# A change to a kernel

A Trainium2 kernel in raw Bass. Each change is traced through the code before it is run; then its result is given, and at the end why.

## The inputs

From the reference program:

~~~python
kernel_name = 'mk_conv_seq_d2_conv_nchw256_r4_4a30dc'
~~~

The reference program's inputs, by name, type and shape:

~~~text
x: float32 [8, 64, 32, 32]
L0_conv_ln1_scale: float32 [64]
L0_conv_ln1_bias: float32 [64]
L0_conv_w_qkv: float32 [64, 192]
L0_conv_b_qkv: float32 [192]
L0_conv_w_proj: float32 [64, 64]
L0_conv_b_proj: float32 [64]
L0_conv_rel_bias_table: float32 [225, 8]
L0_conv_ln2_scale: float32 [64]
L0_conv_ln2_bias: float32 [64]
L0_conv_w_mlp1: float32 [64, 256]
L0_conv_b_mlp1: float32 [256]
L0_conv_w_mlp2: float32 [256, 64]
L0_conv_b_mlp2: float32 [64]
L1_conv_pw1_w: float32 [64, 64]
L1_conv_pw1_b: float32 [64]
L1_conv_fc1_w: float32 [128, 64]
L1_conv_fc1_b: float32 [128]
L1_conv_fc2_w: float32 [64, 128]
L1_conv_fc2_b: float32 [64]
L1_conv_off_w: float32 [6, 64]
L1_conv_off_b: float32 [6]
L1_conv_dw3: float32 [64, 1, 3, 3]
L1_conv_dw5: float32 [64, 1, 5, 5]
L1_conv_dw7: float32 [64, 1, 7, 7]
L1_conv_pw_w: float32 [64, 192]
L1_conv_pw_b: float32 [64]
~~~

## The kernel

This version passes the check below. Parts that the changes do not touch are left out, as marked.

~~~python
import numpy as np
import concourse.bass as bass
from concourse import mybir
from contextlib import ExitStack
B, C, H, W = 8, 64, 32, 32
WS, NH, HD = 8, 8, 8
NB4 = B // 2
PIX = H * W
COLS = NB4 * PIX
G = 512
NG = COLS // G
NW = G // (WS * WS)
T = WS * WS
HIDDEN = 4 * C
KS = C // 2
KERNELS = (3, 5, 7)
TAP = 7
PAD = TAP // 2
PATCH = WS * (2 * WS - 1)
PW = W + 2 * PAD
PIMG = PW * (H + 2 * PAD)
SHIFTS = 128 // KS
NKT = (TAP + 1) // SHIFTS * TAP
SIMG = PW * (PIMG // PW - (SHIFTS - 1))
NTAP = NKT * 2
GATES = ((0, NB4 // 2), (NB4 // 2, NB4 // 2))
EPS1 = 1e-5
SCALE = float(HD) ** -0.5
_p = np.arange(128)
_bh, _c = _p // C, _p % C
def _valid():
    v = np.zeros((128, len(KERNELS), NKT, 2), np.float32)
    for i, k in enumerate(KERNELS):
        o = (TAP - k) // 2
        for shift in range(SHIFTS):
            for t in range(NKT):
                for parity in range(2):
                    dy, dx = SHIFTS * (t // TAP) + shift - parity, t % TAP
                    if o <= dy < TAP - o and o <= dx < TAP - o:
                        v[shift * KS:(shift + 1) * KS, i, t, parity] = 1
    return v.reshape(128, -1)
_CONST = {
# ... lines 43 to 60 left out
NCONST = _n
_WEIGHTS = {"vec": 16, "proj_w": 128, "mlp2_w": 2 * C, "pw1_w": 128, "fc1_w": 2 * C, "fc2_w": C, "off_w": 6,
            "off_bias": 6, "fc2_bias": C, "fuse_w": 3 * C, "taps": 3 * NTAP}
_RAW = {"qkv": 3 * 128, "proj": 128, "mlp1": HIDDEN}
def _columns(sizes):
    at, n = {}, 0
    for name, size in sizes.items():
        at[name] = (n, n + size)
        n += size
    return at, n
_WAT, NWEIGHT = _columns(_WEIGHTS)
_RAT, NRAW = _columns(_RAW)
NFIRST = _AT["average"][1]
def _constants():
    return np.ascontiguousarray(np.concatenate([np.asarray(v, np.float32) for v in _CONST.values()], axis=1))
def conv_seq_kernel(nc, d, out):
    F32, F32R = mybir.dt.float32, mybir.dt.float32r
    ALU, ACT, AX = mybir.AluOpType, mybir.ActivationFunctionType, mybir.AxisListType
    ctx = ExitStack()
    with ctx:
        attention_memory = ExitStack()
        def sb(name, shape, dt=F32, stack=ctx):
            return stack.enter_context(nc.sbuf_tensor(name, shape, dt))
        def sem(name):
            return ctx.enter_context(nc.semaphore(name))
        consts = sb("consts", [128, NCONST])
        center_average = sb("center_average", [128, 2, 128], F32R)
        def const(name):
            a, b = _AT[name]
            return consts[:, a:b]
# ... lines 91 to 94 left out
        def weight(name):
            a, b = _WAT[name]
            return weights[:, a:b]
# ... lines 98 to 123 left out
        def at(name, shape, dt=F32):
            return sb(name, shape, dt, attention_memory)
        q_heads = at("q_heads", [128, 2, NW, NH, T], F32R)
        k_blocks = at("k_blocks", [128, 2, NW, 128], F32R)
# ... lines 128 to 136 left out
        attended, rstd2 = (at(n, [128, G]) for n in ("attended", "rstd2"))
# ... lines 138 to 160 left out
        def gate_memory(space, nb):
            n, a0, out = 2 * nb, 0, {}
            for name, shape in (("off_products", (n, 6)), ("greater", (n, C)), ("equal", (n, C)), ("diag", (n, C)),
                                ("score_rep", (SHIFTS, KS)), ("live", (3, n, NTAP)), ("score_row", (C,)), ("offset", (n, 6)),
                                ("gain", (n, 6)), ("shift", (n, 6)), ("pooled", (2, nb)), ("fc1_out", (n,)), ("score_col", (n,)), ("rank", (n,))):
                size = int(np.prod(shape))
                dims = " ".join("abc"[:len(shape)])
                out[name] = space[:, a0:a0 + size].rearrange(f"p ({dims}) -> p {dims}", **dict(zip("abc", shape)))
                a0 += size
            return out
        gates = (gate_memory(gate0_memory[:], GATES[0][1]), gate_memory(x1[:], GATES[1][1]))
        psum = ctx.enter_context(nc.psum_tensor("psum", [128, 8, 512], F32))
        NORM, MISC0, MISC1, MAX0, PROB0, PV = 0, 1, 2, 3, 5, 7
        S = {n: sem(n) for n in (
            "zeroed", "eps_set", "center_in", "consts_in", "x_first", "x_rest", "qkv_in", "raw_in", "weights_in", "rel_in",
            "pe_qkv_bias", "dv_qkv_bias", "qkv_ready", "pe_biases", "weights_ready", "dv_rel_high", "rel_ready", "dv_center", "dv_scaled", "dv_high",
            "x_high", "ac_x1", "po_pick", "x_low", "square_low", "x1_low", "square2_low", "dv_whole2", "dv_high2",
            "pe_xc", "pe_var", "pe_q", "pe_k", "pe_v", "pe_max", "pe_maxt", "pe_scores", "pe_pv", "pe_proj", "pe_xc2", "pe_var2",
            "ac_sq", "ac_log", "ac_rstd", "ac_q", "ac_q_high", "ac_k", "ac_v", "ac_probs", "ac_proj", "ac_sq2", "ac_log2", "ac_rstd2", "ac_log_sum", "ac_inv",
            "dv_normed", "dv_qb", "dv_kh", "ac_kb", "dv_kb", "dv_q_low", "po_qh", "dv_max", "dv_maxt", "dv_minus", "dv_inv", "dv_att", "dv_x1", "dv_normed2",
            "pe_mlp1", "pe_mlp2", "pe_pw1", "ac_gelu", "ac_mlp", "ac_relu", "dv_x2", "dv_hsum", "dv_rsum",
            "po_images",
            "gate_dve", "gate_pe", "gate_act", "po_product", "dv_product", "dv_whole", "ac_high", "ac_first_high", "first_low_weights",
            "low_weights",
            "shift_in0", "shift_in1", "pe_conv", "dv_result", "out_done")}
        HIDDEN0, MLP, PW1, GATE, CONV0 = 3, 1, (7, 2), 0, 3
        def x_view(g, s):
            base = g * G + s * (G // 2)
            return x[:, bass.ds(base, G // 2)].rearrange("p (a w b) -> p w a b", a=WS, b=WS)
        def stripe(t, s):
            return t[:, s * (G // 2):(s + 1) * (G // 2)].rearrange("p (w a b) -> p w a b", a=WS, b=WS)
        def image_rows(part, n, b4, half):
            img = images[:, part, bass.ds(b4, 1), :].rearrange("p b (y x) -> p (b y) x", x=PW)
            return img[:, PAD + half * 16:PAD + half * 16 + 16, PAD:PAD + W]
        def taps_window(w, m):
            o = (TAP - KERNELS[m]) // 2
            w = w.rearrange("p (h x) (r o) -> p h (x r) o", h=NKT // TAP, r=2)
            return w[:, :, 2 * o:2 * (TAP - o), :]
        def factors(b4, bh, m):
            o = (TAP - KERNELS[m]) // 2
            shape = [128, NKT // TAP, 2 * KERNELS[m], C]
            tap = tap_w[:, m, bass.ds(2 * b4 + bh, 1), :]
            tap = tap.rearrange("p b (h x) -> p (b h) x", h=NKT // TAP)[:, :, 2 * o:2 * (TAP - o)]
            return tap.unsqueeze(3).to_broadcast(shape), fuse_w[:, m, :].unsqueeze(1).unsqueeze(1).to_broadcast(shape)
        GATE_STEPS, GATE_PE, GATE_ACT = 19, 3, 4
        def max_banks(n):
            return (MAX0, MAX0 + 1, MISC0) + ((PROB0, PROB0 + 1) if isinstance(n, int) and n == 0 else ())
        def low_part(engine, whole, high, low):
            return engine.tensor_tensor(low, whole, high.bitcast(F32), ALU.subtract)
        def low_of_x(engine, n):
            for s in range(2):
                ins = low_part(engine, x_view(n, s), stripe(parts[:, 0, :], s), stripe(parts[:, 1, :], s))
            ins.then_inc(S["x_low"], 1)
        def low_of_x1(engine, c):
            engine.wait_ge(S["ac_x1"], c + 1)
            low_part(engine, x1[:, bass.ds(c * G, G)], parts[:, 0, :], parts[:, 1, :]).then_inc(S["x1_low"], 1)
        def low_of_square2(engine, c):
            engine.wait_ge(S["ac_sq2"], c + 1)
            low_part(engine, square2, parts[:, 0, :], parts[:, 1, :]).then_inc(S["square2_low"], 1)
        def low_of_square(engine):
            low_part(engine, square, parts[:, 0, :], parts[:, 1, :]).then_inc(S["square_low"], 1)
        block = ctx.enter_context(nc.Block())
        @block.sync
        def _(sp):
            def load_x(b4, columns, done):
                for bh in range(2):
                    sp.dma_start(x[bh * C:(bh + 1) * C, b4 * PIX + columns.start:b4 * PIX + columns.stop],
                                 d["x"][bh * NB4 + b4, :, columns]).then_inc(done, 16)
            load_x(0, slice(0, G), S["x_first"])
            sp.dma_start(consts[:, NFIRST:], d["consts"][:, NFIRST:]).then_inc(S["consts_in"], 16)
            side = 2 * WS - 1
            run = ((WS - 1) * side + WS) * NH
            for n, name in enumerate(("rel_flipped", "rel_table")):
                src = bass.AP(d[name].tensor, d[name].offset, [[side * NH, WS], [NH, WS], [1, run]])
                sp.dma_start(rel_raw[:, n, :, :].rearrange("p f h -> p (f h)")[:, 0:run], src).then_inc(S["rel_in"], 16)
            nqkv = _RAT["qkv"][1]
            sp.dma_start(raw[:, nqkv:], d["raw"][:, nqkv:]).then_inc(S["raw_in"], 16)
            load_x(0, slice(G, PIX), S["x_rest"])
            sp.dma_start(weights[:, _WAT["vec"][1]:], d["weights"][:, _WAT["vec"][1]:]).then_inc(S["weights_in"], 16)
            for b4 in range(1, NB4):
                load_x(b4, slice(0, PIX), S["x_rest"])
            def copy_images(b4, bh):
                sp.wait_ge(S["po_images"], NB4 + 2 * b4 + 2)
                for r in range(SHIFTS):
                    src = images[bh * C:bh * C + KS, :, bass.ds(b4, 1), r * PW:r * PW + SIMG].rearrange("p l b f -> p (l b) f")
                    sp.dma_start(shifted[r * KS:(r + 1) * KS, bh, :, :].bitcast(F32), src.bitcast(F32)).then_inc(S[f"shift_in{bh}"], 16)
            def store(b4, bh):
                sp.wait_ge(S["dv_result"], 2 * b4 + bh + 1)
                sp.dma_start(out[bass.ds(bh * NB4 + b4, 1), :, :].rearrange("b c f -> (b c) f"),
                             x2[bh * C:(bh + 1) * C, bass.ds(b4 * PIX, PIX)]).then_inc(S["out_done"], 16)
            copy_images(0, 0)
            copy_images(0, 1)
            with sp.Fori(0, NB4 - 1) as i:
                for bh in range(2):
                    sp.wait_ge(S["pe_conv"], 2 * i + bh + 1)
                    copy_images(i + 1, bh)
                    store(i, bh)
            for bh in range(2):
                store(NB4 - 1, bh)
            sp.wait_ge(S["out_done"], 16 * B)
        @block.gpsimd
        def _(pool):
            for t in (q_blocks[:].bitcast(F32), v_blocks[:], k_blocks[:].bitcast(F32), gaps[:]):
                pool.memset(t, 0.0).then_inc(S["zeroed"], 1)
            pool.memset(ones8[:], 1.0).then_inc(S["zeroed"], 1)
            def q_head(n, s, part):
                if part == 0:
                    if not (isinstance(n, int) and n == 0):
                        pool.wait_ge(S["pe_scores"], NW * (n - 1) + 2 * s + 2)
                    pool.wait_ge(S["ac_q_high"], n + 1)
                else:
                    pool.wait_ge(S["dv_q_low"], n + 1)
                shape = [128, NW // 4, NH, T]
                r = slice(s * NW // 4, (s + 1) * NW // 4)
                some = (q_high, q)[part][:].bitcast(F32).rearrange("p (w t) -> p w t", t=T)[:, r]
                ins = pool.tensor_tensor(q_heads[:, part, r], some.unsqueeze(2).to_broadcast(shape),
                                         const("head_of_channel").unsqueeze(1).unsqueeze(3).to_broadcast(shape), ALU.mult)
                if part == 1:
                    ins.then_inc(S["po_qh"], 1)
            def step(g, nxt, prev):
                if nxt is not None:
                    pool.wait_ge(S["x_high"], nxt + 1)
                    low_of_x(pool, nxt)
                q_head(g, 2, 0)
                if nxt is not None:
                    pool.wait_ge(S["ac_sq"], nxt + 1)
                    low_of_square(pool)
                q_head(g, 2, 1)
                q_head(g, 3, 0)
                q_head(g, 3, 1)
                if prev is not None:
                    low_of_x1(pool, prev)
                if nxt is not None:
                    q_head(nxt, 0, 0)
                    q_head(nxt, 0, 1)
                if prev is not None:
                    low_of_square2(pool, prev)
                if nxt is not None:
                    q_head(nxt, 1, 0)
                    q_head(nxt, 1, 1)
            pool.wait_ge(S["consts_in"], 16)
            pool.tensor_tensor(pick[:], const("window_of_row").unsqueeze(2).to_broadcast([128, NW, 128]),
                               const("same_half").unsqueeze(1).to_broadcast([128, NW, 128]), ALU.mult).then_inc(S["po_pick"], 1)
            for s in range(2):
                q_head(0, s, 0)
                q_head(0, s, 1)
            step(0, 1, None)
            with pool.Fori(0, NG // 2 - 1) as i:
                step(2 * i + 1, 2 * i + 2, 2 * i)
                step(2 * i + 2, 2 * i + 3, 2 * i + 1)
            step(NG - 1, None, NG - 2)
            pool.wait_ge(S["pe_scores"], NW * NG)
            for b4 in range(NB4):
                for part in range(2):
                    ins = pool.memset(images[:, part, b4, :].bitcast(F32), 0.0)
                ins.then_inc(S["po_images"], 1)
            pool.wait_ge(S["pe_pv"], 2 * NG)
            pool.memset(ones, 1.0).then_inc(S["zeroed"], 1)
            def low_image(n, b4, half):
                pool.wait_ge(S["ac_relu"], n + 1)
                pool.tensor_tensor(image_rows(1, n, b4, half), relu_out[:, half, :].rearrange("p (y x) -> p y x", x=W),
                                   image_rows(0, n, b4, half).bitcast(F32), ALU.subtract).then_inc(S["po_images"], 1)
            def products(b4, bh):
                u = 2 * b4 + bh
                if u >= 2:
                    pool.wait_ge(S["low_weights"], u - 1)
                pool.tensor_tensor(taps_window(whole_w[:, bh], 2), *factors(b4, bh, 2), ALU.mult).then_inc(S["po_product"], 1)
                if u > 0:
                    pool.wait_ge(S["dv_whole"], u)
                pool.tensor_tensor(product3[:], *factors(b4, bh, 0), ALU.mult).then_inc(S["po_product"], 1)
            def low_weights(b4, bh):
                pool.wait_ge(S["ac_high"], 2 * b4 + bh + 1)
                pool.tensor_tensor(conv_w[bh][:, 1], whole_w[:, bh], conv_w[bh][:, 0].bitcast(F32), ALU.subtract
                                   ).then_inc(S["low_weights"], 1)
# ... lines 335 to 354 left out
        NBLOCKS, NZERO = 3, 6
        @block.scalar
        def _(act):
# ... lines 358 to 361 left out
            def load_tables(which):
                act.add_instruction(mybir.InstLoadActFuncSet(name=nc.get_next_instruction_name(),
                                                             engine=mybir.EngineType.Activation, act_func_set_id=which))
            LN_AND_EXP, GELU = 6, 10
            load_tables(LN_AND_EXP)
            def high_of_x(n):
                for s in range(2):
                    ins = act.copy(stripe(parts[:, 0, :], s), x_view(n, s))
                ins.then_inc(S["x_high"], 1)
            def square_of_centered(n):
                act.wait_ge(S["pe_xc"], n + 1)
                act.activation(parts[:, 0, :], psum[:, NORM, :], ACT.Square)
                act.activation(square, psum[:, NORM, :], ACT.Square).then_inc(S["ac_sq"], 1)
            def inverse_deviation(n):
                act.wait_ge(S["pe_var"], n + 1)
                act.activation(logvar, psum[:, MISC0, :], ACT.Ln, bias=eps[:, 0:1]).then_inc(S["ac_log"], 1)
                act.wait_ge(S["ac_log"], n + 1)
                act.activation(rstd[:], logvar, ACT.Exp, scale=-0.5).then_inc(S["ac_rstd"], 1)
            def evacuate_q_and_k(n):
                act.wait_ge(S["pe_q"], n + 1)
                if not (isinstance(n, int) and n == 0):
                    act.wait_ge(S["po_qh"], 4 * n)
                act.activation(q[:], psum[:, MISC0, :], ACT.Identity, bias=q_bias[:, 0:1], scale=SCALE).then_inc(S["ac_q"], 1)
                act.wait_ge(S["pe_k"], n + 1)
                act.activation(k[:], psum[:, MISC1, :], ACT.Identity, bias=qkv_bias[:, 1:2]).then_inc(S["ac_k"], 1)
                act.activation(q_high[:], psum[:, MISC0, :], ACT.Identity, bias=q_bias[:, 0:1], scale=SCALE).then_inc(S["ac_q_high"], 1)
            def k_block_high(n):
                if not (isinstance(n, int) and n == 0):
                    act.wait_ge(S["pe_scores"], NW * n)
                act.wait_ge(S["ac_k"], n + 1)
                for bh in range(2):
                    r = slice(bh * C, (bh + 1) * C)
                    ins = act.copy(k_blocks[r, 0, :, bh * T:(bh + 1) * T], k[r, :].rearrange("p (w t) -> p w t", t=T))
                ins.then_inc(S["ac_kb"], 1)
            def evacuate_v(n, par):
                act.wait_ge(S["pe_v"], n + 1)
                vb = v_blocks[:, par, :].rearrange("p (w two h e) -> p w two h e", two=2, h=NH, e=32)
                vp = psum[:, MAX0 + 1, :].rearrange("p (w b h e) -> p w b h e", b=2, h=NH, e=HD)
                for odd in range(2):
                    for bh in range(2):
                        act.copy(vb[bh * C:(bh + 1) * C, :, odd, :, bh * HD:(bh + 1) * HD],
                                 vp[odd * T:(odd + 1) * T, :, bh, :, :]).then_inc(S["ac_v"], 1)
            def exponentials(g, w):
                act.wait_ge(S["pe_scores"], NW * g + w + 1)
                act.activation(probs[:, w, :], psum[:, PROB0 + w % 2, :], ACT.Exp).then_inc(S["ac_probs"], 1)
            def evacuate_projection(c):
                act.wait_ge(S["pe_proj"], c + 1)
                act.activation(projected[:], psum[:, MISC1, :], ACT.Identity, bias=proj_bias[:, 0:1]).then_inc(S["ac_proj"], 1)
            def high_of_x1(c):
                act.wait_ge(S["dv_x1"], c + 1)
                act.copy(parts[:, 0, :], x1[:, bass.ds(c * G, G)]).then_inc(S["ac_x1"], 1)
            def square_of_centered2(c):
                act.wait_ge(S["pe_xc2"], c + 1)
                act.activation(parts[:, 0, :], psum[:, NORM, :], ACT.Square)
                act.activation(square2, psum[:, NORM, :], ACT.Square).then_inc(S["ac_sq2"], 1)
            def inverse_deviation2(c):
                act.wait_ge(S["pe_var2"], c + 1)
                act.activation(logvar2, psum[:, MISC1, :], ACT.Ln, bias=eps[:, 0:1]).then_inc(S["ac_log2"], 1)
                act.wait_ge(S["ac_log2"], c + 1)
                act.activation(rstd2[:], logvar2, ACT.Exp, scale=-0.5).then_inc(S["ac_rstd2"], 1)
            def inverse_sums(g):
                act.wait_ge(S["pe_pv"], 2 * g + 1)
                if not (isinstance(g, int) and g == 0):
                    act.wait_ge(S["dv_att"], 2 * g)
                act.activation(inv_sum[:], psum[:, PV, 256:512], ACT.Ln).then_inc(S["ac_log_sum"], 1)
                act.wait_ge(S["ac_log_sum"], g + 1)
                act.activation(inv_sum[:], inv_sum[:], ACT.Exp, scale=-1.0).then_inc(S["ac_inv"], 1)
            def step(g, nxt, prev, par):
                if nxt is not None:
                    high_of_x(nxt)
                    square_of_centered(nxt)
                exponentials(g, 0)
                exponentials(g, 1)
                if nxt is not None:
                    inverse_deviation(nxt)
                exponentials(g, 2)
                if prev is not None:
                    evacuate_projection(prev)
                exponentials(g, 3)
                if nxt is not None:
                    evacuate_q_and_k(nxt)
                if prev is not None:
                    high_of_x1(prev)
                if nxt is not None:
                    evacuate_v(nxt, 1 - par)
                exponentials(g, 4)
                inverse_sums(g)
                if prev is not None:
                    square_of_centered2(prev)
                exponentials(g, 5)
                exponentials(g, 6)
                if prev is not None:
                    inverse_deviation2(prev)
                exponentials(g, 7)
                if nxt is not None:
                    k_block_high(nxt)
# ... lines 458 to 471 left out
            step(NG - 1, None, NG - 2, 1)
            def gelu(n, par, blocks=range(4)):
                for m in blocks:
                    act.wait_ge(S["pe_mlp1"], 4 * n + m + 1)
                    act.activation(hidden[:, par, m, :], psum[:, HIDDEN0 + m, :], ACT.Gelu,
                                   bias=mlp1_bias[:, m % 2:m % 2 + 1]).then_inc(S["ac_gelu"], 1)
            def evacuate_mlp(n, par):
                act.wait_ge(S["pe_mlp2"], n + 1)
                act.activation(mlp_out[:, par, :], psum[:, MLP, :], ACT.Identity, bias=vec[:, 8:9]).then_inc(S["ac_mlp"], 1)
            def relu(n, b4, half):
                act.wait_ge(S["pe_pw1"], n + 1)
                act.wait_ge(S["po_images"], n + NB4 - 1)
                bank = psum[:, PW1[half], :]
                act.activation(relu_out[:, half, :], bank, ACT.Relu, bias=vec[:, 9:10])
                act.activation(image_rows(0, n, b4, half), bank.rearrange("p (y x) -> p y x", x=W), ACT.Relu,
                               bias=vec[:, 9:10]).then_inc(S["ac_relu"], 1)
            def gate(k):
                mem, n = gates[k], 2 * GATES[k][1]
                row = mem["score_row"][0:n]
                act.wait_ge(S["gate_dve"], k * GATE_STEPS + 5)
                act.activation(row, row, ACT.Sigmoid).then_inc(S["gate_act"], 1)
                act.wait_ge(S["gate_dve"], k * GATE_STEPS + 6)
                act.activation(mem["offset"], mem["offset"], ACT.Tanh).then_inc(S["gate_act"], 1)
                act.wait_ge(S["gate_act"], k * GATE_ACT + 2)
                act.activation(mem["gain"], mem["offset"], ACT.Sigmoid).then_inc(S["gate_act"], 1)
                act.activation(mem["shift"], mem["offset"], ACT.Tanh).then_inc(S["gate_act"], 1)
            def high_weights(u, bh):
                act.wait_ge(S["dv_whole"], u + 1)
                if not (isinstance(u, int) and u < 2):
                    act.wait_ge(S["pe_conv"], u - 1)
                if isinstance(u, int) and u == 0:
                    act.copy(conv_w[bh][:, 0, 0:TAP], whole_w[:, bh, 0:TAP]).then_inc(S["ac_first_high"], 1)
                    act.copy(conv_w[bh][:, 0, TAP:], whole_w[:, bh, TAP:]).then_inc(S["ac_high"], 1)
                else:
                    act.copy(conv_w[bh][:, 0], whole_w[:, bh]).then_inc(S["ac_high"], 1)
# ... lines 507 to 541 left out
        def _(pe):
            def over_channels(bank, which):
                for part in range(2):
                    ins = pe.matmul(psum[:, bank, :], center_average[:, which, :], parts[:, part, :], start=part == 0, stop=part == 1)
                return ins
            def centered(n):
                pe.wait_ge(S["x_low"], n + 1)
                over_channels(NORM, 0).then_inc(S["pe_xc"], 1)
            def variance(n, first=False):
                pe.wait_ge(S["square_low"], n + 1)
                if not first:
                    pe.wait_ge(S["dv_maxt"], n)
                over_channels(MISC0, 1).then_inc(S["pe_var"], 1)
            def qkv(n, first=False, second=False):
                pe.wait_ge(S["dv_normed"], n + 1)
                pe.matmul(psum[:, MISC0, :], qkv_w[:, 0, :], normed[:], start=True, stop=True).then_inc(S["pe_q"], 1)
                if not (first or second):
                    pe.wait_ge(S["ac_proj"], n - 1)
                pe.matmul(psum[:, MISC1, :], qkv_w[:, 1, :], normed[:], start=True, stop=True).then_inc(S["pe_k"], 1)
                if not first:
                    pe.wait_ge(S["dv_max"], NW * n)
                for m in range(4):
                    ins = pe.matmul(psum[:, MAX0 + 1, m * 128:(m + 1) * 128], normed[:, m * 128:(m + 1) * 128],
                                    qkv_w[:, 2, :], start=True, stop=True)
                ins.then_inc(S["pe_v"], 1)
            def scores_for_max(n, w):
                if w == 0:
                    pe.wait_ge(S["dv_qb"], n + 1)
                    pe.wait_ge(S["dv_kh"], n + 1)
                if w == 1:
                    pe.wait_ge(S["ac_v"], 4 * (n + 1))
                if w == 2:
                    pe.wait_ge(S["ac_q_high"], n + 1)
                banks = max_banks(n)
                if w >= len(banks):
                    pe.wait_ge(S["dv_max"], NW * n + w + 1 - len(banks))
                bank = psum[:, banks[w % len(banks)], :]
                pe.matmul(bank, q_blocks[:, w, :], k_heads[:, w, :, :], start=True, stop=False)
                pe.matmul(bank, reverse[:], rel[:, 0, :], start=False, stop=True).then_inc(S["pe_max"], 1)
            def transpose_maxima(n):
                pe.wait_ge(S["dv_max"], NW * (n + 1))
                pe.matmul(psum[0:C, MISC0, 0:128], maxima[:], const("ident"), start=True, stop=True).then_inc(S["pe_maxt"], 1)
            def scores(g, w, par):
                if w == 0:
                    pe.wait_ge(S["dv_kb"], 2 * (g + 1))
                    pe.wait_ge(S["dv_minus"], g + 1)
                if not (isinstance(g, int) and NW * g + w < 2):
                    pe.wait_ge(S["ac_probs"], NW * g + w - 1)
                if w % 2 == 0:
                    pe.wait_ge(S["po_qh"], 4 * g + w // 2 + 1)
                bank = psum[:, PROB0 + w % 2, :]
                for k_part, q_part in ((0, 0), (0, 1), (1, 0)):
                    pe.matmul(bank, k_blocks[:, k_part, w, :], q_heads[:, q_part, w, :, :], start=k_part + q_part == 0, stop=False)
                pe.matmul(bank, reverse[:], rel[:, 1, :], start=False, stop=False)
                pe.matmul(bank, pick[:, w, :], minus_max[:, :, :], start=False, stop=True).then_inc(S["pe_scores"], 1)
            def weighted_values(g, quad, par, between=None):
                pe.wait_ge(S["ac_probs"], NW * g + 4 * quad + 4)
                if not (isinstance(g, int) and g == 0 and quad == 0):
                    pe.wait_ge(S["dv_att"], 2 * g + quad)
                for j in range(4):
                    for hh in range(2):
                        for p in range(4):
                            w, head = 4 * quad + p, 4 * hh + j
                            at = (w * NH + head) * 32 - 16 * hh
                            pe.matmul(psum[32 * p:32 * p + 32, PV, j * T:(j + 1) * T], v_blocks[:, par, at:at + 32],
                                      probs[:, w, head * T:(head + 1) * T], start=hh == 0, stop=hh == 1)
                    if between is not None:
# ... lines 609 to 616 left out
            def projection(c):
                pe.wait_ge(S["dv_att"], 2 * (c + 1))
                pe.matmul(psum[:, MISC1, :], proj_w, attended[:], start=True, stop=True).then_inc(S["pe_proj"], 1)
            def centered2(c):
                pe.wait_ge(S["x1_low"], c + 1)
                over_channels(NORM, 0).then_inc(S["pe_xc2"], 1)
            def variance2(c):
                pe.wait_ge(S["square2_low"], c + 1)
                if not (isinstance(c, int) and c >= NG - 2):
                    pe.wait_ge(S["ac_k"], c + 3)
                else:
                    pe.wait_ge(S["ac_proj"], c + 1)
                over_channels(MISC1, 1).then_inc(S["pe_var2"], 1)
            def other_maxima(n, j):
                for w in ((6,), (7,), (), ())[j]:
                    scores_for_max(n, w)
                if j == 3:
                    transpose_maxima(n)
            def step(g, nxt, prev, par):
                if nxt is not None:
                    centered(nxt)
                scores(g, 0, par)
                scores(g, 1, par)
                if nxt is not None:
                    variance(nxt)
                scores(g, 2, par)
                if prev is not None:
                    projection(prev)
                scores(g, 3, par)
                if nxt is not None:
                    qkv(nxt, second=isinstance(nxt, int) and nxt == 1)
                scores(g, 4, par)
                weighted_values(g, 0, par)
                if prev is not None:
                    centered2(prev)
                scores(g, 5, par)
                if nxt is not None:
                    for w in range(2):
                        scores_for_max(nxt, w)
                scores(g, 6, par)
                if prev is not None:
                    variance2(prev)
                if nxt is not None:
                    for w in range(2, 4):
                        scores_for_max(nxt, w)
                scores(g, 7, par)
                if nxt is not None:
                    for w in range(4, 6):
                        scores_for_max(nxt, w)
                weighted_values(g, 1, par, None if nxt is None else lambda j: other_maxima(nxt, j))
            pe.wait_ge(S["dv_center"], 1)
            centered(0)
            pe.wait_ge(S["qkv_in"], 32)
            for m in range(3):
# ... lines 671 to 680 left out
            for w in range(NW):
                scores_for_max(0, w)
            transpose_maxima(0)
            pe.wait_ge(S["po_pick"], 1)
# ... lines 685 to 692 left out
            def mlp1(n, blocks=range(4)):
                pe.wait_ge(S["dv_normed2"], 2 * n + 2)
                for m in blocks:
                    bh, f = m // 2, m % 2
                    if not (isinstance(n, int) and n == 0):
                        pe.wait_ge(S["ac_gelu"], 4 * n + m - 3)
                    for part in range(2):
                        ins = pe.matmul(psum[:, HIDDEN0 + m, :], mlp1_w[:, part, f * 128:(f + 1) * 128],
                                        normed2[:, bh, bass.ds(n * G, G)], start=part == 0, stop=part == 1)
                    ins.then_inc(S["pe_mlp1"], 1)
            def mlp2(n, par):
                if not (isinstance(n, int) and n == 0):
                    pe.wait_ge(S["ac_mlp"], n)
                for f in range(2):
                    for bh in range(2):
                        if f == 0:
                            pe.wait_ge(S["ac_gelu"], 4 * n + 2 * bh + 2)
                        ins = pe.matmul(psum[bh * C:(bh + 1) * C, MLP, :], mlp2_w[:, f, :], hidden[:, par, 2 * bh + f, :],
                                        start=f == 0, stop=f == 1)
                ins.then_inc(S["pe_mlp2"], 1)
            def pointwise1(n, half):
                pe.wait_ge(S["dv_x2"], 2 * (n + 1))
                pe.matmul(psum[:, PW1[half], :], pw1_w, x2[:, bass.ds(n * G, G)], start=True, stop=True).then_inc(S["pe_pw1"], 1)
            def gate_means(k):
                mem, n = gates[k], 2 * GATES[k][1]
                pe.wait_ge(S["gate_dve"], k * GATE_STEPS + 3)
                pe.matmul(psum[:, GATE, 8:8 + 6 * n], ones, mem["off_products"].rearrange("p b t -> p (b t)"), start=True, stop=True)
                pe.matmul(psum[:, GATE, 0:n], fc1_w, gaps[:, 0, 2 * GATES[k][0]:2 * GATES[k][0] + n], start=True,
                          stop=True).then_inc(S["gate_pe"], 1)
            def gate_scores(k):
                mem, n = gates[k], 2 * GATES[k][1]
                pe.wait_ge(S["gate_dve"], k * GATE_STEPS + 4)
                pe.matmul(psum[0:n, GATE, 64:64 + C], mem["fc1_out"], fc2_w, start=True, stop=True).then_inc(S["gate_pe"], 1)
            def gate_spread(k):
                mem, n = gates[k], 2 * GATES[k][1]
                a = _AT["batch_of_row"][0]
                pe.wait_ge(S["gate_dve"], k * GATE_STEPS + 8)
                pe.matmul(psum[:, GATE, 128:128 + n * C], ones8[0:n, :], mem["diag"][0:n], start=True, stop=True)
                pe.matmul(psum[:, GATE, 0:n], mem["score_rep"][0:n], consts[0:n, a:a + n], start=True, stop=True).then_inc(S["gate_pe"], 1)
# ... lines 732 to 787 left out
        def _(dve):
# ... lines 789 to 803 left out
            def other_weights():
                dve.wait_ge(S["raw_in"], 16)
                dve.wait_ge(S["pe_biases"], 1)
                dve.tensor_scalar(mlp1_raw, mlp1_raw, vec[:, 2:3], None, ALU.mult).then_inc(S["dv_scaled"], 1)
                dve.wait_ge(S["dv_scaled"], 1)
                dve.tensor_copy(mlp1_w[:, 0, :], mlp1_raw).then_inc(S["dv_high"], 1)
                dve.wait_ge(S["dv_high"], 1)
                low_part(dve, mlp1_raw, mlp1_w[:, 0, :], mlp1_w[:, 1, :])
                dve.tensor_tensor(mlp1_bias[:], psum[:, PV, 3:5], vec[:, 11:13], ALU.add)
                dve.tensor_tensor(proj_bias[:], psum[:, PV, 5:6], vec[:, 7:8], ALU.add).then_inc(S["weights_ready"], 1)
            def patches(n):
                return rel_raw[:, n, :, :].rearrange("p (a b) h -> p h a b", a=WS)[:, :, :, 0:WS]
            def split_bias():
                dve.wait_ge(S["rel_in"], 32)
                dve.wait_ge(S["consts_in"], 16)
                for n in range(2):
                    ins = dve.tensor_copy(rel[0:T, n, :].rearrange("p (h a b) -> p h a b", h=NH, a=WS), patches(n))
                ins.then_inc(S["dv_rel_high"], 1)
                dve.tensor_copy(reverse[:], const("reverse"))
                dve.wait_ge(S["dv_rel_high"], 1)
                for n in range(2):
                    high = rel[0:T, n, :].bitcast(F32).rearrange("p (h a b) -> p h a b", h=NH, a=WS)
                    ins = dve.tensor_tensor(rel[T:128, n, :].rearrange("p (h a b) -> p h a b", h=NH, a=WS),
                                            patches(n), high, ALU.subtract)
                ins.then_inc(S["rel_ready"], 1)
            def normalise(n):
                dve.wait_ge(S["ac_rstd"], n + 1)
                dve.tensor_tensor(normed[:], psum[:, NORM, :], rstd[:], ALU.mult).then_inc(S["dv_normed"], 1)
            def q_block(n):
                dve.wait_ge(S["ac_q"], n + 1)
                for bh in range(2):
                    r = slice(bh * C, (bh + 1) * C)
                    ins = dve.tensor_copy(q_blocks[r, :, bh * T:(bh + 1) * T], q[r, :].rearrange("p (w t) -> p w t", t=T))
                ins.then_inc(S["dv_qb"], 1)
            def k_head(n):
                dve.wait_ge(S["ac_k"], n + 1)
                for h in range(NH):
                    a = _AT["head_of_channel"][0] + h
                    ins = dve.tensor_scalar(k_heads[:, :, h, :], k[:].rearrange("p (w t) -> p w t", t=T),
                                            consts[:, a:a + 1], None, ALU.mult)
                ins.then_inc(S["dv_kh"], 1)
            def q_low(n):
                dve.wait_ge(S["ac_q_high"], n + 1)
                dve.wait_ge(S["dv_qb"], n + 1)
                low_part(dve, q[:], q_high[:], q[:]).then_inc(S["dv_q_low"], 1)
            def k_block_low(n, bh):
                dve.wait_ge(S["ac_kb"], n + 1)
                r = slice(bh * C, (bh + 1) * C)
                block = k_blocks[r, :, :, bh * T:(bh + 1) * T]
                low_part(dve, k[r, :].rearrange("p (w t) -> p w t", t=T), block[:, 0], block[:, 1]).then_inc(S["dv_kb"], 1)
            def take_maximum(n, w):
                dve.wait_ge(S["pe_max"], NW * n + w + 1)
                dve.tensor_reduce(maxima[:, w * NH:(w + 1) * NH], psum[:, max_banks(n)[w % len(max_banks(n))], :].rearrange("p (h t) -> p h t", t=T),
                                  AX.X, ALU.max).then_inc(S["dv_max"], 1)
            def spread_maxima(n):
                dve.wait_ge(S["pe_maxt"], n + 1)
                dve.tensor_scalar(maxima_t[0:C, :], psum[0:C, MISC0, 0:T], -1.0, None, ALU.mult)
                dve.tensor_scalar(maxima_t[C:128, :], psum[0:C, MISC0, T:2 * T], -1.0, None, ALU.mult).then_inc(S["dv_maxt"], 1)
                dve.wait_ge(S["dv_maxt"], n + 1)
                dve.tensor_tensor(minus_max[:], maxima_t[:].unsqueeze(1).to_broadcast([128, NH, T]),
                                  const("head_of_row").unsqueeze(2).to_broadcast([128, NH, T]), ALU.mult).then_inc(S["dv_minus"], 1)
            def divide_by_sums(g, quad):
                if quad == 0:
                    dve.wait_ge(S["ac_inv"], g + 1)
                else:
                    dve.wait_ge(S["pe_pv"], 2 * g + 2)
                    dve.reciprocal(inv_sum[:], psum[:, PV, 256:512]).then_inc(S["dv_inv"], 1)
                    dve.wait_ge(S["dv_inv"], g + 1)
                for j in range(4):
                    for p in range(4):
                        w = 4 * quad + p
                        ins = dve.tensor_tensor(attended[32 * j:32 * j + 32, w * T:(w + 1) * T],
                                                psum[32 * p:32 * p + 32, PV, j * T:(j + 1) * T],
                                                inv_sum[32 * p:32 * p + 32, j * T:(j + 1) * T], ALU.mult)
                ins.then_inc(S["dv_att"], 1)
            def add_residual(c):
                dve.wait_ge(S["ac_proj"], c + 1)
                for s in range(2):
                    o = x1[:, bass.ds(c * G + s * 256, 256)].rearrange("p (w a b) -> p w a b", a=WS, b=WS)
                    ins = dve.tensor_tensor(o, stripe(projected, s), x_view(c, s), ALU.add)
                ins.then_inc(S["dv_x1"], 1)
            def normalise2(c):
                dve.wait_ge(S["ac_rstd2"], c + 1)
                dve.tensor_tensor(rstd2[:], psum[:, NORM, :], rstd2[:], ALU.mult).then_inc(S["dv_whole2"], 1)
            def add_mlp(n, par):
                dve.wait_ge(S["ac_mlp"], n + 1)
                for s in range(2):
                    o = x2[:, bass.ds(n * G + s * 256, 256)].rearrange("p (a w b) -> p w a b", a=WS, b=WS)
                    i1 = x1[:, bass.ds(n * G + s * 256, 256)].rearrange("p (w a b) -> p w a b", a=WS, b=WS)
                    dve.tensor_tensor(o, stripe(mlp_out[:, par, :], s), i1, ALU.add).then_inc(S["dv_x2"], 1)
            def high_of_normed2(c):
                dve.wait_ge(S["dv_whole2"], c + 1)
                for bh in range(2):
                    r = slice(bh * C, (bh + 1) * C)
                    ins = dve.tensor_copy(normed2[r, bh, bass.ds(c * G, G)], rstd2[r, :])
                ins.then_inc(S["dv_high2"], 1)
            def low_of_normed2(c, bh):
                dve.wait_ge(S["dv_high2"], c + 1)
                r, other = slice(bh * C, (bh + 1) * C), slice((1 - bh) * C, (2 - bh) * C)
                low_part(dve, rstd2[r, :], normed2[r, bh, bass.ds(c * G, G)], normed2[other, bh, bass.ds(c * G, G)]
                         ).then_inc(S["dv_normed2"], 1)
            def step(g, nxt, prev, par):
                if nxt is not None:
                    normalise(nxt)
                if prev is not None:
                    add_residual(prev)
                if nxt is not None:
                    q_block(nxt)
                    k_head(nxt)
                    q_low(nxt)
                divide_by_sums(g, 0)
                if nxt is not None:
                    for w in range(3):
                        take_maximum(nxt, w)
                if prev is not None:
                    normalise2(prev)
                if nxt is not None:
                    for w in range(3, NW):
                        take_maximum(nxt, w)
                    k_block_low(nxt, 0)
                    spread_maxima(nxt)
                    k_block_low(nxt, 1)
                divide_by_sums(g, 1)
                if prev is not None:
                    high_of_normed2(prev)
                    for bh in range(2):
                        low_of_normed2(prev, bh)
            dve.wait_ge(S["ac_sq"], 1)
            low_of_square(dve)
            split_bias()
            normalise(0)
            other_weights()
            dve.wait_ge(S["zeroed"], NBLOCKS)
            q_block(0)
            k_head(0)
            q_low(0)
            for bh in range(2):
                k_block_low(0, bh)
            for w in range(NW):
                take_maximum(0, w)
            spread_maxima(0)
            step(0, 1, None, 0)
            with dve.Fori(0, NG // 2 - 1) as i:
                step(2 * i + 1, 2 * i + 2, 2 * i, 1)
                step(2 * i + 2, 2 * i + 3, 2 * i + 1, 0)
            step(NG - 1, None, NG - 2, 1)
            add_residual(NG - 1)
            low_of_x1(dve, NG - 1)
            add_mlp(0, 0)
            low_of_square2(dve, NG - 1)
            normalise2(NG - 1)
            high_of_normed2(NG - 1)
            for bh in range(2):
                low_of_normed2(NG - 1, bh)
            def pool_image(n, b4, half):
                dve.wait_ge(S["ac_relu"], n + 1)
                dve.tensor_reduce(h_sum[:, bass.ds(n, 1)], psum[:, PW1[half], :], AX.X, ALU.add).then_inc(S["dv_hsum"], 1)
                dve.tensor_reduce(r_sum[:, bass.ds(n, 1)], relu_out[:, half, :], AX.X, ALU.add).then_inc(S["dv_rsum"], 1)
            def step_done(k, n):
                dve.wait_ge(S["gate_dve"], k * GATE_STEPS + n)
# ... lines 964 to 983 left out
            def gate_hidden(k):
                mem, n = gates[k], 2 * GATES[k][1]
                dve.wait_ge(S["gate_pe"], k * GATE_PE + 1)
                dve.tensor_scalar(mem["fc1_out"], psum[:, GATE, 0:n], vec[:, 13:14], 0.0, ALU.add, ALU.max).then_inc(S["gate_dve"], 1)
            def gate_scores(k):
                mem, n = gates[k], 2 * GATES[k][1]
                row = mem["score_row"][0:n]
                dve.wait_ge(S["gate_pe"], k * GATE_PE + 2)
                dve.tensor_tensor(row, psum[0:n, GATE, 64:64 + C], fc2_bias[0:n], ALU.add).then_inc(S["gate_dve"], 1)
                dve.tensor_tensor(mem["offset"], psum[:, GATE, 8:8 + 6 * n].rearrange("p (b t) -> p b t", t=6),
                                  off_bias.unsqueeze(1).to_broadcast([128, n, 6]), ALU.add).then_inc(S["gate_dve"], 1)
            def gate_spread(k):
                mem, n = gates[k], 2 * GATES[k][1]
                row = mem["score_row"][0:n]
                a = _AT["batch_of_row"][0]
                dve.wait_ge(S["gate_act"], k * GATE_ACT + 1)
                dve.tensor_copy(mem["score_rep"][0:n], row[:, 0:KS].unsqueeze(1).to_broadcast([n, SHIFTS, KS])).then_inc(S["gate_dve"], 1)
                dve.tensor_tensor(mem["diag"][0:n], row.unsqueeze(1).to_broadcast([n, n, C]),
                                  consts[0:n, a:a + n].unsqueeze(2).to_broadcast([n, n, C]), ALU.mult).then_inc(S["gate_dve"], 1)
# ... lines 1003 to 1037 left out
            def product_of_5(b4, bh):
                dve.tensor_tensor(product5[:], *factors(b4, bh, 1), ALU.mult).then_inc(S["dv_product"], 1)
# ... lines 1040 to 1051 left out
            def low_weights(b4, bh):
                if b4 == 0 and bh == 0:
                    dve.wait_ge(S["ac_first_high"], 1)
                    low_part(dve, whole_w[:, 0, 0:TAP], conv_w[0][:, 0, 0:TAP], conv_w[0][:, 1, 0:TAP]).then_inc(S["first_low_weights"], 1)
                    dve.wait_ge(S["ac_high"], 1)
                    low_part(dve, whole_w[:, 0, TAP:], conv_w[0][:, 0, TAP:], conv_w[0][:, 1, TAP:]).then_inc(S["low_weights"], 1)
                    return
                dve.wait_ge(S["ac_high"], 2 * b4 + bh + 1)
                dve.tensor_tensor(conv_w[bh][:, 1], whole_w[:, bh], conv_w[bh][:, 0].bitcast(F32), ALU.subtract
                                  ).then_inc(S["low_weights"], 1)
            def result(b4, bh):
                dve.wait_ge(S["pe_conv"], 2 * b4 + bh + 1)
                r = slice(bh * C, (bh + 1) * C)
                image = x2[r, bass.ds(b4 * PIX, PIX)].rearrange("p (y two x) -> p y two x", two=2, x=W)
                for parity in range(2):
                    rows = image[:, :, parity, :]
                    made = psum[parity * C:(parity + 1) * C, CONV0 + bh, :].rearrange("p (y x) -> p y x", x=W)
                    ins = dve.scalar_tensor_tensor(rows, made, vec[parity * C:(parity + 1) * C, 10:11], rows, ALU.add, ALU.add)
                ins.then_inc(S["dv_result"], 1)
# ... lines 1071 to 1109 left out
def _pack(sizes, parts):
    at, n = _columns(sizes)
    packed = np.zeros((128, n), np.float32)
    for name, blocks in parts.items():
        for row, column, v in blocks:
            v = v.reshape(len(v), -1)
            packed[row:row + v.shape[0], at[name][0] + column:at[name][0] + column + v.shape[1]] = v
    return packed
# ... lines 1118 to 1158 left out
def kernel(**inputs):
# ... lines 1160 to 1163 left out
    for name, v in _layout(inputs).items():
        v = np.ascontiguousarray(v)
        arrays[f"in_{name}"] = v
        args[name] = nc.dram_tensor(f"in_{name}", v.shape, mybir.dt.from_np(v.dtype), kind="ExternalInput").ap()
    out = nc.dram_tensor("out", (B, C, PIX), mybir.dt.float32, kind="ExternalOutput").ap()
# ... lines 1169 to 1172 left out
~~~

## The check

Each version is built for the chip and then run in the instruction-level simulator with its race detector on. The run must end, and the outputs must be finite and agree with the reference within bounds. A version can fail by a data race, a semaphore race, a deadlock, NaN or inf, wrong values, a read of memory that it has not written, or a refusal by the build. The simulator fills memory that was never written with NaN and refuses most reads of bytes that still belong to an earlier tile.

## Change 1, to the kernel above

~~~diff
--- before.py
+++ after.py
@@ -177,7 +177,7 @@
             "x_high", "ac_x1", "po_pick", "x_low", "square_low", "x1_low", "square2_low", "dv_whole2", "dv_high2",
             "pe_xc", "pe_var", "pe_q", "pe_k", "pe_v", "pe_max", "pe_maxt", "pe_scores", "pe_pv", "pe_proj", "pe_xc2", "pe_var2",
             "ac_sq", "ac_log", "ac_rstd", "ac_q", "ac_q_high", "ac_k", "ac_v", "ac_probs", "ac_proj", "ac_sq2", "ac_log2", "ac_rstd2", "ac_log_sum", "ac_inv",
-            "dv_normed", "dv_qb", "dv_kh", "ac_kb", "dv_kb", "dv_q_low", "po_qh", "dv_max", "dv_maxt", "dv_minus", "dv_inv", "dv_att", "dv_x1", "dv_normed2",
+            "dv_normed", "dv_qb", "dv_kh", "ac_kb", "dv_kb", "po_kb", "dv_q_low", "po_qh", "dv_max", "dv_maxt", "dv_minus", "dv_inv", "dv_att", "dv_x1", "dv_normed2",
             "pe_mlp1", "pe_mlp2", "pe_pw1", "ac_gelu", "ac_mlp", "ac_relu", "dv_x2", "dv_hsum", "dv_rsum",
             "po_images",
             "gate_dve", "gate_pe", "gate_act", "po_product", "dv_product", "dv_whole", "ac_high", "ac_first_high", "first_low_weights",
@@ -219,6 +219,11 @@
             low_part(engine, square2, parts[:, 0, :], parts[:, 1, :]).then_inc(S["square2_low"], 1)
         def low_of_square(engine):
             low_part(engine, square, parts[:, 0, :], parts[:, 1, :]).then_inc(S["square_low"], 1)
+        def k_block_low(engine, n, bh, done):
+            engine.wait_ge(S["ac_kb"], n + 1)
+            r = slice(bh * C, (bh + 1) * C)
+            both = k_blocks[r, :, :, bh * T:(bh + 1) * T]
+            low_part(engine, k[r, :].rearrange("p (w t) -> p w t", t=T), both[:, 0], both[:, 1]).then_inc(done, 1)
         block = ctx.enter_context(nc.Block())
         @block.sync
         def _(sp):
@@ -277,6 +282,10 @@
                                          const("head_of_channel").unsqueeze(1).unsqueeze(3).to_broadcast(shape), ALU.mult)
                 if part == 1:
                     ins.then_inc(S["po_qh"], 1)
+            def half_of_k_block(n, before):
+                pool.wait_ge(S["po_qh"], before)
+                k_block_low(pool, n, 1, S["po_kb"])
+                pool.wait_ge(S["po_kb"], n + 1)
             def step(g, nxt, prev):
                 if nxt is not None:
                     pool.wait_ge(S["x_high"], nxt + 1)
@@ -298,12 +307,15 @@
                 if nxt is not None:
                     q_head(nxt, 1, 0)
                     q_head(nxt, 1, 1)
+                    half_of_k_block(nxt, 4 * nxt + 2)
             pool.wait_ge(S["consts_in"], 16)
             pool.tensor_tensor(pick[:], const("window_of_row").unsqueeze(2).to_broadcast([128, NW, 128]),
                                const("same_half").unsqueeze(1).to_broadcast([128, NW, 128]), ALU.mult).then_inc(S["po_pick"], 1)
             for s in range(2):
                 q_head(0, s, 0)
                 q_head(0, s, 1)
+                if s == 0:
+                    half_of_k_block(0, 1)
             step(0, 1, None)
             with pool.Fori(0, NG // 2 - 1) as i:
                 step(2 * i + 1, 2 * i + 2, 2 * i)
@@ -418,6 +430,8 @@
                 act.wait_ge(S["pe_var2"], c + 1)
                 act.activation(logvar2, psum[:, MISC1, :], ACT.Ln, bias=eps[:, 0:1]).then_inc(S["ac_log2"], 1)
                 act.wait_ge(S["ac_log2"], c + 1)
+                if not (isinstance(c, int) and c == 0):
+                    act.wait_ge(S["dv_normed2"], 2 * c)
                 act.activation(rstd2[:], logvar2, ACT.Exp, scale=-0.5).then_inc(S["ac_rstd2"], 1)
             def inverse_sums(g):
                 act.wait_ge(S["pe_pv"], 2 * g + 1)
@@ -583,7 +597,8 @@
                 pe.matmul(psum[0:C, MISC0, 0:128], maxima[:], const("ident"), start=True, stop=True).then_inc(S["pe_maxt"], 1)
             def scores(g, w, par):
                 if w == 0:
-                    pe.wait_ge(S["dv_kb"], 2 * (g + 1))
+                    pe.wait_ge(S["dv_kb"], g + 1)
+                    pe.wait_ge(S["po_kb"], g + 1)
                     pe.wait_ge(S["dv_minus"], g + 1)
                 if not (isinstance(g, int) and NW * g + w < 2):
                     pe.wait_ge(S["ac_probs"], NW * g + w - 1)
@@ -654,11 +669,12 @@
                     for w in range(2):
                         scores_for_max(nxt, w)
                 scores(g, 6, par)
+                if nxt is not None:
+                    scores_for_max(nxt, 2)
                 if prev is not None:
                     variance2(prev)
                 if nxt is not None:
-                    for w in range(2, 4):
-                        scores_for_max(nxt, w)
+                    scores_for_max(nxt, 3)
                 scores(g, 7, par)
                 if nxt is not None:
                     for w in range(4, 6):
@@ -846,11 +862,6 @@
                 dve.wait_ge(S["ac_q_high"], n + 1)
                 dve.wait_ge(S["dv_qb"], n + 1)
                 low_part(dve, q[:], q_high[:], q[:]).then_inc(S["dv_q_low"], 1)
-            def k_block_low(n, bh):
-                dve.wait_ge(S["ac_kb"], n + 1)
-                r = slice(bh * C, (bh + 1) * C)
-                block = k_blocks[r, :, :, bh * T:(bh + 1) * T]
-                low_part(dve, k[r, :].rearrange("p (w t) -> p w t", t=T), block[:, 0], block[:, 1]).then_inc(S["dv_kb"], 1)
             def take_maximum(n, w):
                 dve.wait_ge(S["pe_max"], NW * n + w + 1)
                 dve.tensor_reduce(maxima[:, w * NH:(w + 1) * NH], psum[:, max_banks(n)[w % len(max_banks(n))], :].rearrange("p (h t) -> p h t", t=T),
@@ -902,11 +913,16 @@
                 r, other = slice(bh * C, (bh + 1) * C), slice((1 - bh) * C, (2 - bh) * C)
                 low_part(dve, rstd2[r, :], normed2[r, bh, bass.ds(c * G, G)], normed2[other, bh, bass.ds(c * G, G)]
                          ).then_inc(S["dv_normed2"], 1)
-            def step(g, nxt, prev, par):
+            def step(g, nxt, prev, older):
                 if nxt is not None:
                     normalise(nxt)
+                if older is not None:
+                    high_of_normed2(older)
+                    low_of_normed2(older, 0)
                 if prev is not None:
                     add_residual(prev)
+                if older is not None:
+                    low_of_normed2(older, 1)
                 if nxt is not None:
                     q_block(nxt)
                     k_head(nxt)
@@ -920,14 +936,9 @@
                 if nxt is not None:
                     for w in range(3, NW):
                         take_maximum(nxt, w)
-                    k_block_low(nxt, 0)
+                    k_block_low(dve, nxt, 0, S["dv_kb"])
                     spread_maxima(nxt)
-                    k_block_low(nxt, 1)
                 divide_by_sums(g, 1)
-                if prev is not None:
-                    high_of_normed2(prev)
-                    for bh in range(2):
-                        low_of_normed2(prev, bh)
             dve.wait_ge(S["ac_sq"], 1)
             low_of_square(dve)
             split_bias()
@@ -937,16 +948,20 @@
             q_block(0)
             k_head(0)
             q_low(0)
-            for bh in range(2):
-                k_block_low(0, bh)
+            k_block_low(dve, 0, 0, S["dv_kb"])
             for w in range(NW):
                 take_maximum(0, w)
             spread_maxima(0)
-            step(0, 1, None, 0)
-            with dve.Fori(0, NG // 2 - 1) as i:
-                step(2 * i + 1, 2 * i + 2, 2 * i, 1)
-                step(2 * i + 2, 2 * i + 3, 2 * i + 1, 0)
-            step(NG - 1, None, NG - 2, 1)
+            step(0, 1, None, None)
+            step(1, 2, 0, None)
+            with dve.Fori(0, NG // 2 - 2) as i:
+                step(2 * i + 2, 2 * i + 3, 2 * i + 1, 2 * i)
+                step(2 * i + 3, 2 * i + 4, 2 * i + 2, 2 * i + 1)
+            step(NG - 2, NG - 1, NG - 3, NG - 4)
+            step(NG - 1, None, NG - 2, NG - 3)
+            high_of_normed2(NG - 2)
+            for bh in range(2):
+                low_of_normed2(NG - 2, bh)
             add_residual(NG - 1)
             low_of_x1(dve, NG - 1)
             add_mlp(0, 0)
~~~

### Trace

1. The hunks in order.
 - The semaphore list gains `po_kb`.
 - `k_block_low` becomes a shared function that takes the engine and its semaphore. It reads `k` and `k_blocks[r, 0]` and writes `k_blocks[r, 1]`.
 - Pool gains `half_of_k_block` (bh=1), with waits on `po_qh` and `po_kb`. It is called at the end of `step` and once between the first two heads of group 0.
 - ACT gains a wait on `dv_normed2 >= 2*c` before it writes `rstd2`.
 - PE's `scores` waits on `dv_kb >= g+1` and `po_kb >= g+1`. `scores_for_max(nxt, 2)` moves ahead of `variance2(prev)`.
 - DVE loses its own `k_block_low`. `step` takes `older` and runs `high_of_normed2`/`low_of_normed2` one step later. The preamble, loop and tail are recut.

2. Sizes: COLS = 4·1024 = 4096, NG = 8, NW = 8. The DVE sequence is step 0, step 1, `Fori(0, 2)` giving steps 2, 3, 4, 5, then 6 and 7. With i=0 the calls are `step(2,3,1,0)` and `step(3,4,2,1)`; with i=1 they are `step(4,5,3,2)` and `step(5,6,4,3)`; then `step(6,7,5,4)` and `step(7,None,6,5)`. `older` covers 0..5, the lines after the loop do 6, and the old tail does 7. Every group is normalised exactly once.

3. Counts for the new split. DVE increments `dv_kb` once per group (preamble for 0, steps 0..6 for 1..7), so `dv_kb >= g+1` is the right value. Pool increments `po_kb` once for 0 and once in each of steps 0..6, and `po_kb >= g+1` matches. Each has a single incrementing engine, so no foreign increment can meet these waits.

4. Pool's `before` values: `po_qh` rises once per (n, s). After q_head(0,0,·) it is 1, and `half_of_k_block(0, 1)` asks for 1. Step 0 adds (0,2), (0,3), (1,0), (1,1), reaching 6 = 4·1+2. In step 6, nxt=7 asks for 30 = 28+2, which has been issued. No wait asks for an increment from later in Pool's own stream.

5. Could Pool overwrite `k_blocks[64:128, 1]` while PE still reads it for the previous group? Pool waits for `ac_kb >= n+1`; `k_block_high(n)` first does `act.wait_ge(S["pe_scores"], NW * n)`, so all eight scores of group n-1 are complete. The same wait supplies the high part and, through `ac_k`, `k`. PE's next reads wait for `po_kb`. That pair is closed on both sides.

6. Could ACT rewrite `k` for group n while Pool still reads it for n-1? ACT's `evacuate_q_and_k(n)` waits for `po_qh >= 4*n`, whose last increment is q_head(n-1, 3, 1). Pool issues that after `half_of_k_block(n-1)`, which ends in `pool.wait_ge(S["po_kb"], n + 1)`. For n=1 the half runs before q_head(0,1), so `po_qh >= 4` covers it. DVE's half: `k(g+1)` follows exponentials(g,3), hence scores(g,0), hence `dv_kb >= g+1`. Both readers are finished first. The Trainium skill's GPSIMD page warns that successive Pool instructions do not order its cores; here each Pool core reads and writes the same partitions 64..127, and the explicit waits bracket it.

7. Deadlock through Pool's new block? In step g Pool waits for `ac_kb >= g+2`, at the end of ACT's step g. ACT needs scores(g,0..7), which need `po_qh` up to 4g+4 (already issued), `square2_low` for variance2(prev) (issued earlier by Pool), and `dv_normed2 >= 2(g-1)`. DVE supplies the last at the head of step g, after normalise(nxt) and add_residual(prev), which need only ACT's rstd(nxt) and projection(prev), both earlier in ACT's step. Group 0: ACT's preamble is left out, but in the code before the change DVE finished both halves before any maximum, and the shown ACT functions for n=0 wait on no `po_qh`. Nothing shown forms a cycle.

8. `rstd2` lives longer now. For c, ACT's Exp write needs both low parts of c-1: `2*c` is the total after groups 0..c-1. c=0 needs none; a symbolic c=2i at i=0 gives 0. c=6 asks for 12, supplied by `older`=5 in DVE step 7; c=7 asks for 14, supplied by the new lines before add_residual(7). Each low waits on `dv_high2`, so the high copy's read is done too. normalise2(c) then waits for `ac_rstd2`. The overwrite hazard is covered for the named buffer.

9. Do `square2` or `logvar2` share bytes with `rstd2`? They are used as views, and lines 98-123, where they would be made, are left out. ACT writes them before the new wait, and low_of_normed2(older, 1) runs after add_residual, so sharing would be a hazard. The printed line allocates `attended, rstd2` as separate tensors and shows no sharing; this remains unseen.

10. Does the earlier `scores_for_max(nxt, 2)` hit a busy bank? For nxt ≥ 1 `max_banks` is (3, 4, 1), so w=2 writes MISC0 = bank 1. Its ACT readers, logvar, q and q_high, end by `ac_q_high >= n+1`, which w=2 waits on; DVE's spread_maxima of the previous group ended by variance's `dv_maxt`. variance2 writes MISC1 = bank 2, after `ac_k >= c+3`. w=3 still waits for `dv_max >= NW*n+1`, and DVE takes maxima 0..2 before normalise2, so the order has no circular wait.

11. Does NORM suffer from the later normalise? normalise2(prev) stays where it was, before maxima 3..7, and transpose_maxima waits for all eight before PE's next centered. The delayed copies read SBUF `rstd2` only. PE's mlp1 waits `2*n + 2` on `dv_normed2`, whose order is kept, 16 at the end.

12. Legality: Pool's subtract touches only SBUF, with inputs and output on partitions 64..127; the PSUM page's ban on GpSimd is respected. The `low_part` form already runs on Pool. `k`, `k_blocks`, `T`, `C` are visible in the outer scope. One added semaphore leaves the list below the 256 on the core, of which some are reserved.

13. Weighing: no fault follows from the printed lines. The riskiest new access is Pool's read of `k[64:128]` against ACT's next write, closed by `act.wait_ge(S["po_qh"], 4 * n)` together with Pool's wait on `po_kb`. The residual risk is a race through an unseen alias of `rstd2`. The forecast is that the version should pass.

Verdict before the run: it passes the check (chance of passing: 82 in 100).

### Result

The version passed the check.

## Why change 1 passed

A near version failed with a data race:

~~~text
RaceCondition: Single-core race (core 0)
WRITE(rstd2) without proper synchronization with prior op READ(rstd2) which is DVE instruction #487, but this WRITE is only synchronized with DVE instructions through #486.
Prior Instruction I-2956 : DVE TensorTensor wait:S[dv_high2]>=6 out=[dt.float32r@normed2_set+6656:[[8192, 64], [1, 512]]] in=[dt.float32@rstd2_set+32768:[[512, 64], [1, 512]], dt.float32@normed2_set+530944:[[8192, 64], [1, 512]]] op=AluOpType.subtract  update:S[dv_normed2]++1
[cut]
~~~

From that version to this one:

~~~diff
--- before.py
+++ after.py
@@ -431,4 +431,6 @@
                 act.activation(logvar2, psum[:, MISC1, :], ACT.Ln, bias=eps[:, 0:1]).then_inc(S["ac_log2"], 1)
                 act.wait_ge(S["ac_log2"], c + 1)
+                if not (isinstance(c, int) and c == 0):
+                    act.wait_ge(S["dv_normed2"], 2 * c)
                 act.activation(rstd2[:], logvar2, ACT.Exp, scale=-0.5).then_inc(S["ac_rstd2"], 1)
             def inverse_sums(g):
~~~

The deferral keeps `rstd2` alive into the next step. DVE now reads group c-1 in `low_of_normed2(older, 1)`, after `add_residual(prev)`, while ACT rewrites `rstd2` for group c. The added `act.wait_ge(S["dv_normed2"], 2 * c)` counts both low parts of groups 0..c-1, so the Exp cannot start before the last read ends.

The near version differs only by that wait. Its message gives a DVE subtract with `wait:S[dv_high2]>=6`, so group 5, reading `rstd2` from partition 64 (32768 / 512), so bh=1. The unordered write is ACT's Exp, by the code likely c=6 in step 7. The message says the write is ordered only through #486, with #487 the read. #486 is likely the last residual add, reached by `act.wait_ge(S["dv_x1"], c + 1)` in `high_of_x1(6)`, which ACT runs before `inverse_deviation2(6)`.

In earlier steps `q_block(nxt)` follows the read; PE's `scores_for_max(nxt, 0)` waits on its `dv_qb` before `variance2(prev)`, and ACT waits for `pe_var2`. Step 7 has no `nxt`, so that chain is gone. For c=7 the deferred group 6 runs before `add_residual(7)`, whose `dv_x1` ACT needs. The rule comes from code and message: an overwrite by another engine needs a wait that covers the last reader, directly or through a chain like that of the earlier steps.

The trace in hindsight. The forecast was right. Step 8 decided it: 2*c with c=6 is 12, the count after group 5, exactly the read in the near version's message.

Step 6's "each Pool core reads and writes the same partitions 64..127" is false: each core has its own 16, counted from the operand's start, so 64 partitions take four cores. The bracketing waits on `po_qh` and `po_kb` still stand.

Step 11's "read SBUF `rstd2` only" is false: `low_of_normed2` also reads `normed2`, likewise in SBUF.

Step 13 ranked the read of `k` as riskiest; the demonstrated risk was `rstd2`.

Steps 7, 8, 9 and 11 lean on left-out lines (ACT preamble and loop, views, `weighted_values`). The run settles step 9's alias doubt for the checker; the chip was not run.

To carry over. When a read of a reused buffer is deferred into the next step, count its completion against the next writer's wait in every step, above all the last, where a missing `nxt` removes the indirect ordering.
